# A change to a kernel

A Trainium2 kernel in raw Bass. Each change is traced through the code before it is run; then its result is given, and at the end why.

## The kernel

This version passes the check below.

~~~python
import concourse.bass as bass
from concourse import mybir
F32 = mybir.dt.float32
ALU = mybir.AluOpType
ACT = mybir.ActivationFunctionType
P = 128
QUAD = 32
NF = 27
D = 128
BATCH = 2048
TILES = BATCH // P
PAIRS = TILES // 2
CTX = 16
H1, H2 = 512, 256
C1, C2 = H1 // P, H2 // P
TG = 4
NTG = -(-NF // TG)
SG = 4
RG = 8
ROUNDS = P // (SG * RG)
NJ = NF - 1
JS = 7
def features_of(g):
    return list(range(TG * g, min(TG * g + TG, NF)))
def build(nc, dense_ctx, ids, tables, W1, b1, W2, b2, W3, out):
    ids_tiles = ids.rearrange("(p t) f -> p t f", t=TILES)
    ctx_tiles = dense_ctx.rearrange("(p t) c -> p t c", t=TILES)
    from contextlib import ExitStack
    stack = ExitStack()
    with stack:
        def sb(name, shape, dt=F32):
            return stack.enter_context(nc.sbuf_tensor(name, shape, dt))
        def ps(name, shape):
            return stack.enter_context(nc.psum_tensor(name, shape, F32))
        def sem(name):
            return stack.enter_context(nc.semaphore(name))
        ids_sb = [sb(f"ids_{h}", [P, NF], mybir.dt.int32) for h in range(2)]
        ctx_sb = [sb(f"ctx_{h}", [P, CTX]) for h in range(2)]
        rows = [sb(f"rows_{h}", [P, NF, D]) for h in range(2)]
        embT = [sb(f"embT_{h}", [P, P, QUAD]) for h in range(2)]
        dots = sb("dots", [P, JS, 2 * P])
        w1_sb = sb("w1_sb", [P, JS, H1])
        w2_sb = sb("w2_sb", [P, C1, H2])
        w3_sb = sb("w3_sb", [P, C2])
        b1_sb = sb("b1_sb", [P, C1])
        b2_sb = sb("b2_sb", [P, C2])
        h1_sb = sb("h1_sb", [P, C1, 2 * P])
        h2_sb = sb("h2_sb", [P, C2, 2 * P])
        y_sb = sb("y_sb", [P, TILES])
        ident = sb("ident", [P, P])
        pT = [ps(f"pT_{n}", [P, TG, P]) for n in range(2)]
        pG = [ps(f"pG_{n}", [P, RG, P]) for n in range(2)]
        pM = [ps(f"pM_{n}", [P, 2, 2 * P]) for n in range(2)]
        pY = pM[0][:, 1, 0:2]
        consts_loaded = sem("consts_loaded")
        w1_zeroed = sem("w1_zeroed")
        ident_steps = sem("ident_steps")
        zeroed = sem("zeroed")
        ids_loaded = [sem(f"ids_loaded_{h}") for h in range(2)]
        ctx_loaded = [sem(f"ctx_loaded_{h}") for h in range(2)]
        arrived = [[sem(f"arrived_{h}_{g}") for g in range(NTG)] for h in range(2)]
        rows_free = sem("rows_free")
        tiles_begun = sem("tiles_begun")
        transposed = sem("transposed")
        embT_v = sem("embT_v")
        embT_s = sem("embT_s")
        ctx_copied = sem("ctx_copied")
        multiplied = sem("multiplied")
        dots_v = sem("dots_v")
        dots_s = sem("dots_s")
        h1_summed = sem("h1_summed")
        h1_v, h1_s = sem("h1_v"), sem("h1_s")
        h2_summed = sem("h2_summed")
        h2_v, h2_s = sem("h2_v"), sem("h2_s")
        y_summed = sem("y_summed")
        y_copied = sem("y_copied")
        stored = sem("stored")
        N_CONSTS = (NF - 1) + 1 + 4
        block = stack.enter_context(nc.Block())
        @block.sync
        def _(sp):
            def load_tile(h, i):
                sp.dma_start(ids_sb[h][:, :], ids_tiles[:, 2 * i + h, :]).then_inc(ids_loaded[h], 16)
                sp.dma_start(ctx_sb[h][:, :], ctx_tiles[:, 2 * i + h, :]).then_inc(ctx_loaded[h], 16)
            for h in range(2):
                load_tile(h, 0)
            sp.dma_start(w2_sb[:, :, :], W2.rearrange("(c p) n -> p c n", p=P)).then_inc(consts_loaded, 16)
            sp.dma_start(w3_sb[:, :], W3.rearrange("(c p) o -> p (c o)", p=P),
                         allow_slow_non_contiguous=True).then_inc(consts_loaded, 16)
            sp.dma_start(b1_sb[:, :], b1.rearrange("(c p) -> p c", p=P),
                         allow_slow_non_contiguous=True).then_inc(consts_loaded, 16)
            sp.dma_start(b2_sb[:, :], b2.rearrange("(c p) -> p c", p=P),
                         allow_slow_non_contiguous=True).then_inc(consts_loaded, 16)
            with sp.Fori(1, PAIRS) as i:
                for h in range(2):
                    sp.wait_ge(transposed, 2 * NTG * i + NTG * (h - 1))
                    load_tile(h, i)
            sp.wait_ge(y_copied, PAIRS + 1)
            sp.dma_start(out.rearrange("(p t) o -> p (t o)", t=TILES), y_sb[:, :]).then_inc(stored, 16)
            sp.wait_ge(stored, 16)
        @block.gpsimd
        def _(pool):
            def gather_pair(i, first):
                for h in range(2):
                    if not first:
                        pool.wait_ge(transposed, 2 * NTG * i + NTG * (h - 1))
                        pool.sem_inc(rows_free, 1)
                    pool.wait_ge(ids_loaded[h], 16 * i + 16)
                    pool.sem_inc(tiles_begun, 1)
                    for g in range(NTG):
                        for f in features_of(g):
                            pool.indirect_dma_start(
                                rows[h][:, f, :], None, tables[f],
                                bass.IndirectOffsetOnAxis(ids_sb[h][:, f:f + 1], 0),
                            ).then_inc(arrived[h][g], 16)
            pool.memset(ident[:, :], 0.0).then_inc(ident_steps, 1)
            pool.wait_ge(ident_steps, 1)
            pool.affine_select(out=ident[:, :], in_=ident[:, :], compare_op=ALU.not_equal, fill=1.0,
                               base=0, pattern=[[-1, P]], channel_multiplier=1).then_inc(ident_steps, 1)
            gather_pair(0, True)
            with pool.Fori(1, PAIRS) as i:
                gather_pair(i, False)
        @block.tensor
        def _(pe):
            def transpose_group(h, g, i, first=False):
                n = NTG * h + g
                pe.wait_ge(arrived[h][g], 16 * len(features_of(g)) * (i + 1))
                if n >= 2 or not first:
                    pe.wait_ge((embT_v, embT_s)[n % 2], NTG * i + n // 2)
                for k, f in enumerate(features_of(g)):
                    last = nc.tensor.transpose(pT[n % 2][:, k, :], rows[h][:, f, :], ident[:, :])
                if g == NTG - 1:
                    pe.wait_ge(ctx_loaded[h], 16 * i + 16)
                    last = nc.tensor.transpose(pT[n % 2][0:CTX, TG - 1, :], ctx_sb[h][:, :], ident[:, :])
                last.then_inc(transposed, 1)
            def multiply_round(h, k, i, first=False):
                if k == 0:
                    pe.wait_ge(embT_v, NTG * i + (4, 7)[h])
                    pe.wait_ge(embT_s, NTG * i + (3, 7)[h])
                if not (first and k < 2):
                    pe.wait_ge(dots_v, 2 * ROUNDS * i + ROUNDS * h + k - 1)
                    pe.wait_ge(dots_s, 2 * ROUNDS * i + ROUNDS * h + k - 1)
                for n in range(RG):
                    s = SG * (RG * k + n)
                    last = nc.tensor.matmul(
                        pG[k % 2][:, n, 0:SG * NJ],
                        embT[h][:, s:s + SG, :].rearrange("p s f -> p (s f)"),
                        embT[h][:, s:s + SG, 1:NF], start=True, stop=True)
                last.then_inc(multiplied, 1)
            def layer1(i):
                pe.wait_ge(dots_v, 2 * ROUNDS * (i + 1))
                pe.wait_ge(dots_s, 2 * ROUNDS * (i + 1))
                pe.wait_ge(ctx_copied, 2 * i + 2)
                pe.wait_ge(y_copied, i + 1)
                for c in range(C1):
                    for s in range(JS):
                        last = nc.tensor.matmul(pM[c // 2][:, c % 2, :], w1_sb[:, s, P * c:P * c + P], dots[:, s, :],
                                                start=(s == 0), stop=(s == JS - 1))
                    if c % 2:
                        last.then_inc(h1_summed, 1)
            def layer2(i):
                pe.wait_ge(h1_s, 2 * i + 2)
                pe.wait_ge(h1_v, 2 * i + 2)
                for c in range(C2):
                    for k in range(C1):
                        last = nc.tensor.matmul(pM[c][:, 0, :], w2_sb[:, k, P * c:P * c + P], h1_sb[:, k, :],
                                                start=(k == 0), stop=(k == C1 - 1))
                    last.then_inc(h2_summed, 1)
            def layer3(i):
                pe.wait_ge(h2_s, i + 1)
                pe.wait_ge(h2_v, i + 1)
                for h in range(2):
                    for k in range(C2):
                        last = nc.tensor.matmul(pY[:, h:h + 1], h2_sb[:, k, P * h:P * h + P],
                                                w3_sb[:, k:k + 1], start=(k == 0), stop=(k == C2 - 1))
                last.then_inc(y_summed, 1)
            pe.wait_ge(ident_steps, 2)
            for g in range(NTG):
                transpose_group(0, g, 0, first=True)
            pe.wait_ge(zeroed, 3)
            for g in range(NTG):
                transpose_group(1, g, 0, first=True)
                if g < ROUNDS:
                    multiply_round(0, g, 0, first=True)
            pe.wait_ge(consts_loaded, 16 * N_CONSTS)
            with pe.Fori(1, PAIRS) as i:
                for g in range(NTG):
                    if g == 5:
                        layer2(i - 1)
                    if g == 6:
                        layer3(i - 1)
                    transpose_group(0, g, i)
                    if g < ROUNDS:
                        multiply_round(1, g, i - 1)
                    if g == 4:
                        layer1(i - 1)
                for g in range(NTG):
                    transpose_group(1, g, i)
                    if g < ROUNDS:
                        multiply_round(0, g, i)
            for g in range(ROUNDS):
                multiply_round(1, g, PAIRS - 1)
            layer1(PAIRS - 1)
            layer2(PAIRS - 1)
            layer3(PAIRS - 1)
        def copy_dots(copy, h, k, quadrants, done):
            for q in quadrants:
                for r in range(4):
                    j0, j1 = max(JS * r, 1), min(JS * r + JS, NF)
                    s0 = P * h + SG * RG * k + q
                    last = copy(
                        dots[QUAD * r:QUAD * r + QUAD, j0 - JS * r:j1 - JS * r, s0:s0 + SG * RG - SG + 1:SG]
                        .rearrange("p j n -> p n j"),
                        pG[k % 2][QUAD * q:QUAD * q + QUAD, :, NJ * q + j0 - 1:NJ * q + j1 - 1])
            last.then_inc(done, 1)
        def embT_of(h, g):
            f = features_of(g)
            return embT[h][:, :, f[0]:f[-1] + 1].rearrange("p s f -> p f s")
        @block.vector
        def _(dve):
            def copy_group(h, g, i):
                n = NTG * h + g
                if n % 2 == 0:
                    dve.wait_ge(transposed, 2 * NTG * i + n + 1)
                    if g == NTG - 1:
                        nc.vector.tensor_copy(dots[0:CTX, 0, P * h:P * h + P], pT[0][0:CTX, TG - 1, :])\
                            .then_inc(ctx_copied, 1)
                    nc.vector.tensor_copy(embT_of(h, g), pT[0][:, 0:len(features_of(g)), :]).then_inc(embT_v, 1)
            def copy_round(h, k, i):
                dve.wait_ge(multiplied, 2 * ROUNDS * i + ROUNDS * h + k + 1)
                copy_dots(nc.vector.tensor_copy, h, k, (0, 1), dots_v)
            def relu1(i):
                dve.wait_ge(h1_summed, 2 * i + 2)
                for c in (2, 3):
                    nc.vector.tensor_scalar(h1_sb[:, c, :], pM[1][:, c % 2, :], b1_sb[:, c:c + 1], 0.0, ALU.add, ALU.max)\
                        .then_inc(h1_v, 1)
            def relu2(i):
                dve.wait_ge(h2_summed, C2 * i + 2)
                nc.vector.tensor_scalar(h2_sb[:, 1, :], pM[1][:, 0, :], b2_sb[:, 1:2], 0.0, ALU.add, ALU.max)\
                    .then_inc(h2_v, 1)
            def copy_y(i):
                dve.wait_ge(y_summed, i + 1)
                nc.vector.tensor_copy(y_sb[:, bass.ds(2 * i, 2)], pY).then_inc(y_copied, 1)
            nc.vector.memset(w1_sb[:, :, :], 0.0).then_inc(w1_zeroed, 1)
            nc.vector.memset(embT[0][:, :, NF:QUAD], 0.0).then_inc(zeroed, 1)
            nc.vector.memset(embT[1][:, :, NF:QUAD], 0.0).then_inc(zeroed, 1)
            nc.vector.memset(dots[:, :, :], 0.0).then_inc(zeroed, 1)
            nc.vector.memset(y_sb[:, :], 0.0).then_inc(y_copied, 1)
            dve.wait_ge(zeroed, 3)
            for g in range(NTG):
                copy_group(0, g, 0)
            for g in range(NTG):
                copy_group(1, g, 0)
                if g < ROUNDS:
                    copy_round(0, g, 0)
            dve.wait_ge(consts_loaded, 16 * N_CONSTS)
            with dve.Fori(1, PAIRS) as i:
                for g in range(NTG):
                    if g == 5:
                        relu2(i - 1)
                    if g == 6:
                        copy_y(i - 1)
                    copy_group(0, g, i)
                    if g < ROUNDS:
                        copy_round(1, g, i - 1)
                    if g == 4:
                        relu1(i - 1)
                for g in range(NTG):
                    copy_group(1, g, i)
                    if g < ROUNDS:
                        copy_round(0, g, i)
            for g in range(ROUNDS):
                copy_round(1, g, PAIRS - 1)
            relu1(PAIRS - 1)
            relu2(PAIRS - 1)
            copy_y(PAIRS - 1)
        @block.scalar
        def _(act):
            def copy_group(h, g, i):
                n = NTG * h + g
                if n % 2 == 1:
                    act.wait_ge(transposed, 2 * NTG * i + n + 1)
                    if g == NTG - 1:
                        nc.scalar.copy(dots[0:CTX, 0, P * h:P * h + P], pT[1][0:CTX, TG - 1, :]).then_inc(ctx_copied, 1)
                    nc.scalar.copy(embT_of(h, g), pT[1][:, 0:len(features_of(g)), :]).then_inc(embT_s, 1)
            def copy_round(h, k, i):
                act.wait_ge(multiplied, 2 * ROUNDS * i + ROUNDS * h + k + 1)
                copy_dots(nc.scalar.copy, h, k, (2, 3), dots_s)
            def relu1(i):
                act.wait_ge(h1_summed, 2 * i + 1)
                for c in (0, 1):
                    nc.scalar.activation(h1_sb[:, c, :], pM[0][:, c, :], ACT.Relu, bias=b1_sb[:, c:c + 1]).then_inc(h1_s, 1)
            def relu2(i):
                act.wait_ge(h2_summed, C2 * i + 1)
                nc.scalar.activation(h2_sb[:, 0, :], pM[0][:, 0, :], ACT.Relu, bias=b2_sb[:, 0:1]).then_inc(h2_s, 1)
            act.wait_ge(w1_zeroed, 1)
            for j in range(1, NF):
                r, s, first = j // JS, j % JS, j * (j - 1) // 2
                act.dma_start(w1_sb[QUAD * r:QUAD * r + j, s, :], W1[first:first + j, :]).then_inc(consts_loaded, 16)
            act.dma_start(w1_sb[0:CTX, 0, :], W1[NF * (NF - 1) // 2:, :]).then_inc(consts_loaded, 16)
            act.wait_ge(zeroed, 3)
            for g in range(NTG):
                copy_group(0, g, 0)
            for g in range(NTG):
                copy_group(1, g, 0)
                if g < ROUNDS:
                    copy_round(0, g, 0)
            act.wait_ge(consts_loaded, 16 * N_CONSTS)
            with act.Fori(1, PAIRS) as i:
                for g in range(NTG):
                    if g == 5:
                        relu2(i - 1)
                    copy_group(0, g, i)
                    if g < ROUNDS:
                        copy_round(1, g, i - 1)
                    if g == 4:
                        relu1(i - 1)
                for g in range(NTG):
                    copy_group(1, g, i)
                    if g < ROUNDS:
                        copy_round(0, g, i)
            for g in range(ROUNDS):
                copy_round(1, g, PAIRS - 1)
            relu1(PAIRS - 1)
            relu2(PAIRS - 1)
_TABLES = [f"tbl_{f}" for f in range(NF)]
_INS = ["dense_ctx", "ids", *_TABLES, "W_top1", "b_top1", "W_top2", "b_top2", "W_top3"]
def kernel(**inputs):
    import numpy as _np
    import concourse.bacc as _bacc
    from concourse import mybir as _mybir
    from concourse.bass_utils import run_bass_kernel_spmd as _run
    nc = _bacc.Bacc("TRN2", target_bir_lowering=False, num_devices=1)
    arrays, aps = {}, {}
    for name in _INS:
        a = _np.ascontiguousarray(inputs[name])
        arrays[f"in_{name}_dram"] = a
        aps[name] = nc.dram_tensor(f"in_{name}_dram", a.shape, _mybir.dt.from_np(a.dtype), kind="ExternalInput").ap()
    out = nc.dram_tensor("out_0_dram", (BATCH, 1), _mybir.dt.float32, kind="ExternalOutput").ap()
    build(nc, aps["dense_ctx"], aps["ids"], [aps[t] for t in _TABLES], aps["W_top1"], aps["b_top1"],
          aps["W_top2"], aps["b_top2"], aps["W_top3"], out)
    r = _run(nc, [arrays], core_ids=[0])
    return r.results[0]["out_0_dram"]
~~~

## The check

Each version is built for the chip and then run in the instruction-level simulator with its race detector on. The run must end, and the outputs must be finite and agree with the reference within bounds. A version can fail by a data race, a semaphore race, a deadlock, NaN or inf, wrong values, a read of memory that it has not written, or a refusal by the build. The simulator fills memory that was never written with NaN and refuses most reads of bytes that still belong to an earlier tile.

## Change 1, to the kernel above

~~~diff
--- before.py
+++ after.py
@@ -1,6 +1,9 @@
 import concourse.bass as bass
 from concourse import mybir
 F32 = mybir.dt.float32
+BF16 = mybir.dt.bfloat16
+F16 = mybir.dt.float16
+I32 = mybir.dt.int32
 ALU = mybir.AluOpType
 ACT = mybir.ActivationFunctionType
 P = 128
@@ -13,18 +16,44 @@
 CTX = 16
 H1, H2 = 512, 256
 C1, C2 = H1 // P, H2 // P
-TG = 4
-NTG = -(-NF // TG)
 SG = 4
 RG = 8
 ROUNDS = P // (SG * RG)
 NJ = NF - 1
 JS = 7
-def features_of(g):
-    return list(range(TG * g, min(TG * g + TG, NF)))
+PICKED = (17, 18, 26, 24, 0, 12)
+NPICK = len(PICKED)
+GATHERED = [f for f in range(NF) if f not in PICKED]
+VOCAB = 1000
+VP = 125
+VC = VOCAB // VP
+PARTS = 3
+NHOT = 3
+TG = 4
+GROUPS = [GATHERED[n:n + TG] for n in range(0, len(GATHERED), TG)]
+NTG = len(GROUPS)
+assert len(GROUPS[-1]) + 2 <= TG
+FIRST_TILE = [("rows", 0), ("rows", 1), ("rows", 2), ("rows", 3), ("pick", 0), ("pick", 1),
+              ("rows", 4), ("pick", 2), ("pick", 3), ("rows", 5), ("pick", 4), ("pick", 5)]
+SECOND_TILE = [("rows", g) for g in range(NTG)]
+HALF = (len(FIRST_TILE) + len(SECOND_TILE)) // 2
+HALF_FIRST = len(FIRST_TILE) // 2
+assert 2 * HALF == len(FIRST_TILE) + len(SECOND_TILE) and len(FIRST_TILE) % 2 == 0
+def runs(features):
+    out = []
+    for k, f in enumerate(features):
+        if out and out[-1][1] + out[-1][2] == f:
+            out[-1] = (out[-1][0], out[-1][1], out[-1][2] + 1)
+        else:
+            out.append((k, f, 1))
+    return out
+def emb_count(i, h, kind, k):
+    n = len(FIRST_TILE) + SECOND_TILE.index((kind, k)) if h else FIRST_TILE.index((kind, k))
+    return 2 * HALF * i + n + 1
 def build(nc, dense_ctx, ids, tables, W1, b1, W2, b2, W3, out):
     ids_tiles = ids.rearrange("(p t) f -> p t f", t=TILES)
     ctx_tiles = dense_ctx.rearrange("(p t) c -> p t c", t=TILES)
+    ids_rows = nc.dram_tensor("ids_rows", (NPICK, BATCH), F16, kind="Internal").ap()
     from contextlib import ExitStack
     stack = ExitStack()
     with stack:
@@ -34,10 +63,10 @@
             return stack.enter_context(nc.psum_tensor(name, shape, F32))
         def sem(name):
             return stack.enter_context(nc.semaphore(name))
-        ids_sb = [sb(f"ids_{h}", [P, NF], mybir.dt.int32) for h in range(2)]
-        ctx_sb = [sb(f"ctx_{h}", [P, CTX]) for h in range(2)]
-        rows = [sb(f"rows_{h}", [P, NF, D]) for h in range(2)]
-        embT = [sb(f"embT_{h}", [P, P, QUAD]) for h in range(2)]
+        ids_sb = [sb(f"ids_{h}", [P, NF], I32) for h in range(2)]
+        ctx_sb = sb("ctx_sb", [P, 2, CTX])
+        rows = [sb(f"rows_{h}", [P, len(GATHERED), D]) for h in range(2)]
+        embT = sb("embT", [P, 2 * P, QUAD])
         dots = sb("dots", [P, JS, 2 * P])
         w1_sb = sb("w1_sb", [P, JS, H1])
         w2_sb = sb("w2_sb", [P, C1, H2])
@@ -48,23 +77,44 @@
         h2_sb = sb("h2_sb", [P, C2, 2 * P])
         y_sb = sb("y_sb", [P, TILES])
         ident = sb("ident", [P, P])
-        pT = [ps(f"pT_{n}", [P, TG, P]) for n in range(2)]
+        ids_all = sb("ids_all", [P, TILES, NF], I32)
+        ids_f32 = sb("ids_f32", [P, NPICK, TILES])
+        ids_f16 = sb("ids_f16", [NPICK * TILES, P], F16)
+        ids_bc = sb("ids_bc", [P, NPICK, BATCH], F16)
+        row_of_i32 = sb("row_of_i32", [P, VC], I32)
+        row_of = sb("row_of", [P, VC])
+        table_f32 = [sb(f"table_f32_{n}", [P, VC * D]) for n in range(2)]
+        table_rest = sb("table_rest", [P, VC * D])
+        parts = sb("parts", [P, NPICK, PARTS, VC * D], BF16)
+        hot = sb("hot", [P, NHOT, VC, 2 * P], BF16)
+        pE = [ps(f"pE_{n}", [P, TG, P]) for n in range(2)]
         pG = [ps(f"pG_{n}", [P, RG, P]) for n in range(2)]
         pM = [ps(f"pM_{n}", [P, 2, 2 * P]) for n in range(2)]
         pY = pM[0][:, 1, 0:2]
-        consts_loaded = sem("consts_loaded")
+        pI = pM[0][:, 0, 0:P]
+        w_loaded = sem("w_loaded")
+        ids_all_loaded = sem("ids_all_loaded")
+        ids_cast = sem("ids_cast")
+        ids_turned = sem("ids_turned")
+        ids_f16_made = sem("ids_f16_made")
+        ids_rows_stored = sem("ids_rows_stored")
+        ids_bc_loaded = sem("ids_bc_loaded")
+        row_of_steps = sem("row_of_steps")
+        table_loaded = [sem(f"table_loaded_{n}") for n in range(2)]
+        part_v = sem("part_v")
+        part_s = sem("part_s")
         w1_zeroed = sem("w1_zeroed")
         ident_steps = sem("ident_steps")
         zeroed = sem("zeroed")
         ids_loaded = [sem(f"ids_loaded_{h}") for h in range(2)]
-        ctx_loaded = [sem(f"ctx_loaded_{h}") for h in range(2)]
+        ctx_loaded = sem("ctx_loaded")
         arrived = [[sem(f"arrived_{h}_{g}") for g in range(NTG)] for h in range(2)]
         rows_free = sem("rows_free")
         tiles_begun = sem("tiles_begun")
-        transposed = sem("transposed")
+        hot_made = sem("hot_made")
+        emb_ready = sem("emb_ready")
         embT_v = sem("embT_v")
         embT_s = sem("embT_s")
-        ctx_copied = sem("ctx_copied")
         multiplied = sem("multiplied")
         dots_v = sem("dots_v")
         dots_s = sem("dots_s")
@@ -75,26 +125,48 @@
         y_summed = sem("y_summed")
         y_copied = sem("y_copied")
         stored = sem("stored")
-        N_CONSTS = (NF - 1) + 1 + 4
+        W_DMAS = (NF - 1) + 1 + 4
         block = stack.enter_context(nc.Block())
         @block.sync
         def _(sp):
-            def load_tile(h, i):
+            def load_ids(h, i):
                 sp.dma_start(ids_sb[h][:, :], ids_tiles[:, 2 * i + h, :]).then_inc(ids_loaded[h], 16)
-                sp.dma_start(ctx_sb[h][:, :], ctx_tiles[:, 2 * i + h, :]).then_inc(ctx_loaded[h], 16)
-            for h in range(2):
-                load_tile(h, 0)
-            sp.dma_start(w2_sb[:, :, :], W2.rearrange("(c p) n -> p c n", p=P)).then_inc(consts_loaded, 16)
+            def load_ctx(i):
+                sp.dma_start(ctx_sb[:, :, :], ctx_tiles[:, bass.ds(2 * i, 2), :]).then_inc(ctx_loaded, 16)
+            def load_table(k):
+                sp.dma_start(table_f32[k % 2][0:VP, :], tables[PICKED[k]].rearrange("(p c) d -> p (c d)", c=VC))\
+                  .then_inc(table_loaded[k % 2], 16)
+            load_ids(0, 0)
+            sp.dma_start(ids_all[:, :, :], ids_tiles).then_inc(ids_all_loaded, 16)
+            load_table(0)
+            load_table(1)
+            load_ids(1, 0)
+            load_ctx(0)
+            sp.wait_ge(ids_f16_made, 1)
+            sp.dma_start(ids_rows.rearrange("f (t p) -> (f t) p", p=P), ids_f16[:, :]).then_inc(ids_rows_stored, 16)
+            sp.wait_ge(ids_rows_stored, 16)
+            sp.dma_start(ids_bc[:, :, :], ids_rows.partition_broadcast(P)).then_inc(ids_bc_loaded, 16)
+            for k in range(2, NPICK):
+                sp.wait_ge(part_v, 2 * (k - 2) + 1)
+                sp.wait_ge(part_s, 2 * (k - 2) + 1)
+                load_table(k)
+            sp.wait_ge(w1_zeroed, 1)
+            for j in range(1, NF):
+                r, s, first = j // JS, j % JS, j * (j - 1) // 2
+                sp.dma_start(w1_sb[QUAD * r:QUAD * r + j, s, :], W1[first:first + j, :]).then_inc(w_loaded, 16)
+            sp.dma_start(w1_sb[0:CTX, 0, :], W1[NF * (NF - 1) // 2:, :]).then_inc(w_loaded, 16)
+            sp.dma_start(w2_sb[:, :, :], W2.rearrange("(c p) n -> p c n", p=P)).then_inc(w_loaded, 16)
             sp.dma_start(w3_sb[:, :], W3.rearrange("(c p) o -> p (c o)", p=P),
-                         allow_slow_non_contiguous=True).then_inc(consts_loaded, 16)
+                         allow_slow_non_contiguous=True).then_inc(w_loaded, 16)
             sp.dma_start(b1_sb[:, :], b1.rearrange("(c p) -> p c", p=P),
-                         allow_slow_non_contiguous=True).then_inc(consts_loaded, 16)
+                         allow_slow_non_contiguous=True).then_inc(w_loaded, 16)
             sp.dma_start(b2_sb[:, :], b2.rearrange("(c p) -> p c", p=P),
-                         allow_slow_non_contiguous=True).then_inc(consts_loaded, 16)
+                         allow_slow_non_contiguous=True).then_inc(w_loaded, 16)
             with sp.Fori(1, PAIRS) as i:
                 for h in range(2):
-                    sp.wait_ge(transposed, 2 * NTG * i + NTG * (h - 1))
-                    load_tile(h, i)
+                    sp.wait_ge(emb_ready, emb_count(i - 1, h, "rows", NTG - 1))
+                    load_ids(h, i)
+                load_ctx(i)
             sp.wait_ge(y_copied, PAIRS + 1)
             sp.dma_start(out.rearrange("(p t) o -> p (t o)", t=TILES), y_sb[:, :]).then_inc(stored, 16)
             sp.wait_ge(stored, 16)
@@ -103,17 +175,18 @@
             def gather_pair(i, first):
                 for h in range(2):
                     if not first:
-                        pool.wait_ge(transposed, 2 * NTG * i + NTG * (h - 1))
+                        pool.wait_ge(emb_ready, emb_count(i - 1, h, "rows", NTG - 1))
                         pool.sem_inc(rows_free, 1)
                     pool.wait_ge(ids_loaded[h], 16 * i + 16)
                     pool.sem_inc(tiles_begun, 1)
                     for g in range(NTG):
-                        for f in features_of(g):
+                        for k, f in enumerate(GROUPS[g]):
                             pool.indirect_dma_start(
-                                rows[h][:, f, :], None, tables[f],
+                                rows[h][:, TG * g + k, :], None, tables[f],
                                 bass.IndirectOffsetOnAxis(ids_sb[h][:, f:f + 1], 0),
                             ).then_inc(arrived[h][g], 16)
             pool.memset(ident[:, :], 0.0).then_inc(ident_steps, 1)
+            pool.iota(row_of_i32[:, :], [[1, VC]], base=0, channel_multiplier=VC).then_inc(row_of_steps, 1)
             pool.wait_ge(ident_steps, 1)
             pool.affine_select(out=ident[:, :], in_=ident[:, :], compare_op=ALU.not_equal, fill=1.0,
                                base=0, pattern=[[-1, P]], channel_multiplier=1).then_inc(ident_steps, 1)
@@ -122,35 +195,45 @@
                 gather_pair(i, False)
         @block.tensor
         def _(pe):
-            def transpose_group(h, g, i, first=False):
-                n = NTG * h + g
-                pe.wait_ge(arrived[h][g], 16 * len(features_of(g)) * (i + 1))
+            def bank_free(n, i, first):
                 if n >= 2 or not first:
-                    pe.wait_ge((embT_v, embT_s)[n % 2], NTG * i + n // 2)
-                for k, f in enumerate(features_of(g)):
-                    last = nc.tensor.transpose(pT[n % 2][:, k, :], rows[h][:, f, :], ident[:, :])
-                if g == NTG - 1:
-                    pe.wait_ge(ctx_loaded[h], 16 * i + 16)
-                    last = nc.tensor.transpose(pT[n % 2][0:CTX, TG - 1, :], ctx_sb[h][:, :], ident[:, :])
-                last.then_inc(transposed, 1)
+                    pe.wait_ge((embT_v, embT_s)[n % 2], HALF * i + n // 2)
+            def transpose_group(h, g, n, i, first=False):
+                pe.wait_ge(arrived[h][g], 16 * len(GROUPS[g]) * (i + 1))
+                bank_free(n, i, first)
+                for k in range(len(GROUPS[g])):
+                    last = nc.tensor.transpose(pE[n % 2][:, k, :], rows[h][:, TG * g + k, :], ident[:, :])
+                if g == NTG - 1 and h == 1:
+                    pe.wait_ge(ctx_loaded, 16 * i + 16)
+                    for k in range(2):
+                        last = nc.tensor.transpose(pE[n % 2][0:CTX, TG - 2 + k, :], ctx_sb[:, k, :], ident[:, :])
+                last.then_inc(emb_ready, 1)
+            def pick(k, n, i, first=False):
+                pe.wait_ge(hot_made, NPICK * i + k + 1)
+                bank_free(n, i, first)
+                for c in range(VC):
+                    for part in range(PARTS):
+                        last = nc.tensor.matmul(
+                            pE[n % 2][:, 0:2, :].rearrange("p a b -> p (a b)"), parts[0:VP, k, part, D * c:D * c + D],
+                            hot[0:VP, k % NHOT, c, :], start=(c + part == 0), stop=(c == VC - 1 and part == PARTS - 1))
+                last.then_inc(emb_ready, 1)
             def multiply_round(h, k, i, first=False):
                 if k == 0:
-                    pe.wait_ge(embT_v, NTG * i + (4, 7)[h])
-                    pe.wait_ge(embT_s, NTG * i + (3, 7)[h])
+                    pe.wait_ge(embT_v, HALF * i + (HALF_FIRST, HALF)[h])
+                    pe.wait_ge(embT_s, HALF * i + (HALF_FIRST, HALF)[h])
                 if not (first and k < 2):
                     pe.wait_ge(dots_v, 2 * ROUNDS * i + ROUNDS * h + k - 1)
                     pe.wait_ge(dots_s, 2 * ROUNDS * i + ROUNDS * h + k - 1)
                 for n in range(RG):
-                    s = SG * (RG * k + n)
+                    s = P * h + SG * (RG * k + n)
                     last = nc.tensor.matmul(
                         pG[k % 2][:, n, 0:SG * NJ],
-                        embT[h][:, s:s + SG, :].rearrange("p s f -> p (s f)"),
-                        embT[h][:, s:s + SG, 1:NF], start=True, stop=True)
+                        embT[:, s:s + SG, :].rearrange("p s f -> p (s f)"),
+                        embT[:, s:s + SG, 1:NF], start=True, stop=True)
                 last.then_inc(multiplied, 1)
             def layer1(i):
                 pe.wait_ge(dots_v, 2 * ROUNDS * (i + 1))
                 pe.wait_ge(dots_s, 2 * ROUNDS * (i + 1))
-                pe.wait_ge(ctx_copied, 2 * i + 2)
                 pe.wait_ge(y_copied, i + 1)
                 for c in range(C1):
                     for s in range(JS):
@@ -174,30 +257,38 @@
                         last = nc.tensor.matmul(pY[:, h:h + 1], h2_sb[:, k, P * h:P * h + P],
                                                 w3_sb[:, k:k + 1], start=(k == 0), stop=(k == C2 - 1))
                 last.then_inc(y_summed, 1)
+            def first_tile(i, first):
+                for n, (kind, k) in enumerate(FIRST_TILE):
+                    if kind == "rows":
+                        transpose_group(0, k, n, i, first)
+                        if not first and k < ROUNDS:
+                            multiply_round(1, k, i - 1)
+                    else:
+                        pick(k, n, i, first)
+            def second_tile(i, first):
+                for g in range(NTG):
+                    transpose_group(1, g, len(FIRST_TILE) + g, i, first)
+                    if g == 0 and not first:
+                        layer1(i - 1)
+                    if 1 <= g <= ROUNDS:
+                        multiply_round(0, g - 1, i, first)
+                    if g == 2 and not first:
+                        layer2(i - 1)
+                    if g == 3 and not first:
+                        layer3(i - 1)
             pe.wait_ge(ident_steps, 2)
-            for g in range(NTG):
-                transpose_group(0, g, 0, first=True)
-            pe.wait_ge(zeroed, 3)
-            for g in range(NTG):
-                transpose_group(1, g, 0, first=True)
-                if g < ROUNDS:
-                    multiply_round(0, g, 0, first=True)
-            pe.wait_ge(consts_loaded, 16 * N_CONSTS)
+            pe.wait_ge(ids_cast, 1)
+            nc.tensor.transpose(pI[0:NPICK * TILES, :], ids_f32[:, :, :].rearrange("p f t -> p (f t)"), ident[:, :])\
+                .then_inc(ids_turned, 1)
+            pe.wait_ge(part_v, 2 * NPICK)
+            pe.wait_ge(part_s, 2 * NPICK)
+            first_tile(0, True)
+            pe.wait_ge(zeroed, 2)
+            second_tile(0, True)
+            pe.wait_ge(w_loaded, 16 * W_DMAS)
             with pe.Fori(1, PAIRS) as i:
-                for g in range(NTG):
-                    if g == 5:
-                        layer2(i - 1)
-                    if g == 6:
-                        layer3(i - 1)
-                    transpose_group(0, g, i)
-                    if g < ROUNDS:
-                        multiply_round(1, g, i - 1)
-                    if g == 4:
-                        layer1(i - 1)
-                for g in range(NTG):
-                    transpose_group(1, g, i)
-                    if g < ROUNDS:
-                        multiply_round(0, g, i)
+                first_tile(i, False)
+                second_tile(i, False)
             for g in range(ROUNDS):
                 multiply_round(1, g, PAIRS - 1)
             layer1(PAIRS - 1)
@@ -213,19 +304,32 @@
                         .rearrange("p j n -> p n j"),
                         pG[k % 2][QUAD * q:QUAD * q + QUAD, :, NJ * q + j0 - 1:NJ * q + j1 - 1])
             last.then_inc(done, 1)
-        def embT_of(h, g):
-            f = features_of(g)
-            return embT[h][:, :, f[0]:f[-1] + 1].rearrange("p s f -> p f s")
+        def copy_embeddings(copy, bank, h, kind, k, done):
+            if kind == "pick":
+                f = PICKED[k]
+                last = copy(embT[:, :, f], bank[:, 0:2, :].rearrange("p a b -> p (a b)"))
+            else:
+                if h == 1 and k == NTG - 1:
+                    copy(dots[0:CTX, 0, :], bank[0:CTX, TG - 2:TG, :].rearrange("p a b -> p (a b)"))
+                for at, f, count in runs(GROUPS[k]):
+                    last = copy(embT[:, P * h:P * h + P, f:f + count].rearrange("p s f -> p f s"),
+                                bank[:, at:at + count, :])
+            last.then_inc(done, 1)
         @block.vector
         def _(dve):
-            def copy_group(h, g, i):
-                n = NTG * h + g
+            def copy_bank(h, n, kind, k, i):
                 if n % 2 == 0:
-                    dve.wait_ge(transposed, 2 * NTG * i + n + 1)
-                    if g == NTG - 1:
-                        nc.vector.tensor_copy(dots[0:CTX, 0, P * h:P * h + P], pT[0][0:CTX, TG - 1, :])\
-                            .then_inc(ctx_copied, 1)
-                    nc.vector.tensor_copy(embT_of(h, g), pT[0][:, 0:len(features_of(g)), :]).then_inc(embT_v, 1)
+                    dve.wait_ge(emb_ready, 2 * HALF * i + n + 1)
+                    copy_embeddings(nc.vector.tensor_copy, pE[0], h, kind, k, embT_v)
+            def make_hot(k, i, first):
+                if k >= NHOT:
+                    dve.wait_ge(emb_ready, emb_count(i, 0, "pick", k - NHOT))
+                elif not first:
+                    dve.wait_ge(emb_ready, emb_count(i - 1, 0, "pick", k + NHOT * ((NPICK - 1 - k) // NHOT)))
+                for c in range(VC):
+                    last = nc.vector.tensor_scalar(hot[0:VP, k % NHOT, c, :], ids_bc[0:VP, k, bass.ds(2 * P * i, 2 * P)],
+                                                   row_of[0:VP, c:c + 1], None, ALU.is_equal)
+                last.then_inc(hot_made, 1)
             def copy_round(h, k, i):
                 dve.wait_ge(multiplied, 2 * ROUNDS * i + ROUNDS * h + k + 1)
                 copy_dots(nc.vector.tensor_copy, h, k, (0, 1), dots_v)
@@ -241,34 +345,55 @@
             def copy_y(i):
                 dve.wait_ge(y_summed, i + 1)
                 nc.vector.tensor_copy(y_sb[:, bass.ds(2 * i, 2)], pY).then_inc(y_copied, 1)
+            def first_tile(i, first):
+                if first:
+                    make_hot(0, i, first)
+                    make_hot(1, i, first)
+                for n, (kind, k) in enumerate(FIRST_TILE):
+                    if kind == "pick" and k + 2 < NPICK:
+                        make_hot(k + 2, i, first)
+                    copy_bank(0, n, kind, k, i)
+                    if kind == "rows" and not first and k < ROUNDS:
+                        copy_round(1, k, i - 1)
+                        if k % 2:
+                            make_hot(k // 2, i, first)
+            def second_tile(i, first):
+                for g in range(NTG):
+                    copy_bank(1, len(FIRST_TILE) + g, "rows", g, i)
+                    if g == 0 and not first:
+                        relu1(i - 1)
+                    if 1 <= g <= ROUNDS:
+                        copy_round(0, g - 1, i)
+                    if g == 2 and not first:
+                        relu2(i - 1)
+                    if g == 3 and not first:
+                        copy_y(i - 1)
+            dve.wait_ge(ids_all_loaded, 16)
+            for k, f in enumerate(PICKED):
+                last = nc.vector.tensor_copy(ids_f32[:, k, :], ids_all[:, :, f])
+            last.then_inc(ids_cast, 1)
+            dve.wait_ge(row_of_steps, 1)
+            nc.vector.tensor_copy(row_of[:, :], row_of_i32[:, :]).then_inc(row_of_steps, 1)
             nc.vector.memset(w1_sb[:, :, :], 0.0).then_inc(w1_zeroed, 1)
-            nc.vector.memset(embT[0][:, :, NF:QUAD], 0.0).then_inc(zeroed, 1)
-            nc.vector.memset(embT[1][:, :, NF:QUAD], 0.0).then_inc(zeroed, 1)
+            nc.vector.memset(embT[:, :, NF:QUAD], 0.0).then_inc(zeroed, 1)
             nc.vector.memset(dots[:, :, :], 0.0).then_inc(zeroed, 1)
             nc.vector.memset(y_sb[:, :], 0.0).then_inc(y_copied, 1)
-            dve.wait_ge(zeroed, 3)
-            for g in range(NTG):
-                copy_group(0, g, 0)
-            for g in range(NTG):
-                copy_group(1, g, 0)
-                if g < ROUNDS:
-                    copy_round(0, g, 0)
-            dve.wait_ge(consts_loaded, 16 * N_CONSTS)
+            for k in range(NPICK):
+                table = table_f32[k % 2][0:VP, :]
+                dve.wait_ge(part_s, 2 * k + 1)
+                nc.vector.tensor_tensor(table_rest[0:VP, :], table, parts[0:VP, k, 0, :], ALU.subtract)\
+                    .then_inc(part_v, 1)
+                dve.wait_ge(part_s, 2 * k + 2)
+                nc.vector.tensor_tensor(parts[0:VP, k, 2, :], table_rest[0:VP, :], parts[0:VP, k, 1, :], ALU.subtract)\
+                    .then_inc(part_v, 1)
+            dve.wait_ge(row_of_steps, 2)
+            dve.wait_ge(ids_bc_loaded, 16)
+            first_tile(0, True)
+            second_tile(0, True)
+            dve.wait_ge(w_loaded, 16 * W_DMAS)
             with dve.Fori(1, PAIRS) as i:
-                for g in range(NTG):
-                    if g == 5:
-                        relu2(i - 1)
-                    if g == 6:
-                        copy_y(i - 1)
-                    copy_group(0, g, i)
-                    if g < ROUNDS:
-                        copy_round(1, g, i - 1)
-                    if g == 4:
-                        relu1(i - 1)
-                for g in range(NTG):
-                    copy_group(1, g, i)
-                    if g < ROUNDS:
-                        copy_round(0, g, i)
+                first_tile(i, False)
+                second_tile(i, False)
             for g in range(ROUNDS):
                 copy_round(1, g, PAIRS - 1)
             relu1(PAIRS - 1)
@@ -276,13 +401,10 @@
             copy_y(PAIRS - 1)
         @block.scalar
         def _(act):
-            def copy_group(h, g, i):
-                n = NTG * h + g
+            def copy_bank(h, n, kind, k, i):
                 if n % 2 == 1:
-                    act.wait_ge(transposed, 2 * NTG * i + n + 1)
-                    if g == NTG - 1:
-                        nc.scalar.copy(dots[0:CTX, 0, P * h:P * h + P], pT[1][0:CTX, TG - 1, :]).then_inc(ctx_copied, 1)
-                    nc.scalar.copy(embT_of(h, g), pT[1][:, 0:len(features_of(g)), :]).then_inc(embT_s, 1)
+                    act.wait_ge(emb_ready, 2 * HALF * i + n + 1)
+                    copy_embeddings(nc.scalar.copy, pE[1], h, kind, k, embT_s)
             def copy_round(h, k, i):
                 act.wait_ge(multiplied, 2 * ROUNDS * i + ROUNDS * h + k + 1)
                 copy_dots(nc.scalar.copy, h, k, (2, 3), dots_s)
@@ -293,32 +415,34 @@
             def relu2(i):
                 act.wait_ge(h2_summed, C2 * i + 1)
                 nc.scalar.activation(h2_sb[:, 0, :], pM[0][:, 0, :], ACT.Relu, bias=b2_sb[:, 0:1]).then_inc(h2_s, 1)
-            act.wait_ge(w1_zeroed, 1)
-            for j in range(1, NF):
-                r, s, first = j // JS, j % JS, j * (j - 1) // 2
-                act.dma_start(w1_sb[QUAD * r:QUAD * r + j, s, :], W1[first:first + j, :]).then_inc(consts_loaded, 16)
-            act.dma_start(w1_sb[0:CTX, 0, :], W1[NF * (NF - 1) // 2:, :]).then_inc(consts_loaded, 16)
-            act.wait_ge(zeroed, 3)
-            for g in range(NTG):
-                copy_group(0, g, 0)
-            for g in range(NTG):
-                copy_group(1, g, 0)
-                if g < ROUNDS:
-                    copy_round(0, g, 0)
-            act.wait_ge(consts_loaded, 16 * N_CONSTS)
+            def first_tile(i, first):
+                for n, (kind, k) in enumerate(FIRST_TILE):
+                    copy_bank(0, n, kind, k, i)
+                    if kind == "rows" and not first and k < ROUNDS:
+                        copy_round(1, k, i - 1)
+            def second_tile(i, first):
+                for g in range(NTG):
+                    copy_bank(1, len(FIRST_TILE) + g, "rows", g, i)
+                    if g == 0 and not first:
+                        relu1(i - 1)
+                    if 1 <= g <= ROUNDS:
+                        copy_round(0, g - 1, i)
+                    if g == 2 and not first:
+                        relu2(i - 1)
+            act.wait_ge(ids_turned, 1)
+            nc.scalar.copy(ids_f16[:, :], pI[0:NPICK * TILES, :]).then_inc(ids_f16_made, 1)
+            for k in range(NPICK):
+                act.wait_ge(table_loaded[k % 2], 16 * (k // 2) + 16)
+                nc.scalar.copy(parts[0:VP, k, 0, :], table_f32[k % 2][0:VP, :]).then_inc(part_s, 1)
+                act.wait_ge(part_v, 2 * k + 1)
+                nc.scalar.copy(parts[0:VP, k, 1, :], table_rest[0:VP, :]).then_inc(part_s, 1)
+            act.wait_ge(zeroed, 2)
+            first_tile(0, True)
+            second_tile(0, True)
+            act.wait_ge(w_loaded, 16 * W_DMAS)
             with act.Fori(1, PAIRS) as i:
-                for g in range(NTG):
-                    if g == 5:
-                        relu2(i - 1)
-                    copy_group(0, g, i)
-                    if g < ROUNDS:
-                        copy_round(1, g, i - 1)
-                    if g == 4:
-                        relu1(i - 1)
-                for g in range(NTG):
-                    copy_group(1, g, i)
-                    if g < ROUNDS:
-                        copy_round(0, g, i)
+                first_tile(i, False)
+                second_tile(i, False)
             for g in range(ROUNDS):
                 copy_round(1, g, PAIRS - 1)
             relu1(PAIRS - 1)
~~~

### Trace

1. The diff, in its order.
- Constants: PICKED (6 tables), GATHERED, GROUPS, FIRST_TILE, SECOND_TILE, `runs`, `emb_count`.
- Buffers: DRAM `ids_rows`; one `ctx_sb`; one `embT` of 256 samples; `ids_all`, `ids_f32`, `ids_f16`, `ids_bc`, `row_of`, `table_f32`, `table_rest`, `parts`, `hot`. `pE` replaces `pT`, and `pI` aliases `pM[0]`.
- Semaphores: `emb_ready` replaces `transposed`; `ctx_copied` goes; `zeroed` now ends at 2.
- SP: loads tables, bounces ids through DRAM, loads the weights.
- Pool: iota, gathers by GROUPS.
- PE: `pick` matmuls, new order of groups, rounds and layers.
- DVE and ACT: table split, `make_hot`, bank copies in the new order.

2. Constants. GATHERED has 21 entries: [1-4], [5-8], [9,10,11,13], [14,15,16,19], [20-23], [25], so NTG = 6. FIRST_TILE has 12 entries, SECOND_TILE 6, HALF = 9, HALF_FIRST = 6. Even n goes to DVE and odd n to ACT: 6 each in the first tile and 3 each in the second, matching 6 and 9 in `multiply_round`.

3. Space. New buffers per partition: 1728 + 384 + 256 + 24576 + 64 + 8192 + 4096 + 36864 + 12288 = 88448 bytes. `rows` takes 21504, `embT` 32768, `w1_sb` 14336, `dots` 7168, and the others about 11 KB. The total is near 171 KiB, below the roughly 208 KiB usable. PSUM: 2 banks pE, 4 pG, 2 pM, which is 8.

4. Ids path. `ids_f32[p,k,t]` is transposed to `pI[16k+t, p]`, 96 rows. `ids_f16` goes to `ids_rows[f, 128t+p]`, and SP waits `ids_rows_stored` 16 before reading it back. Columns 256i to 256i+255 of `ids_bc` are then tiles 2i and 2i+1, the column order of `embT`. Ids below 1000 are exact in fp16. The first later write to `pM[0]` is `layer1(0)`, behind `dots_s`, which ACT raises after its copy of `pI`.

5. Table path. "(p c) d -> p (c d)" with c = 8 puts row 8p+c on partition p, and iota gives the same 8p+c. It needs 1000 rows in each picked table; the inputs are not printed. `row_of` is written by DVE after `row_of_steps` 1 and read after 2.

6. Split. For k = 0, ACT writes part 0 (part_s 1), DVE writes `table_rest` (part_v 1), ACT writes part 1 (part_s 2), and DVE writes part 2 (part_v 2). Does SP overwrite `table_f32[0]` early at k = 2? It waits part_v 1 and part_s 1, after both readers. `table_rest` for k = 1 is rewritten after part_s 3, so ACT's read is over; the other reader is DVE's preceding subtract, an earlier entry of the strict FIFO queue. Its cross-instruction read-after-write, the case the Trainium skill's VectorE page warns about, goes through ACT's wait and part_s 2k+2. Three bf16 parts carry the fp32 value nearly whole.

7. `hot` slots. In pair 0, `make_hot(3)` waits emb_ready 5, which pick 0 (n = 4) raises; `make_hot(4)` waits 6, `make_hot(5)` waits 8. In pair i, slots 0, 1 and 2 wait for picks 3, 4 and 5 of pair i-1, their last users. `hot_made` is 6i+k+1 and the making order is 0 to 5. Closed.

8. Could the picks deadlock? DVE reaches `make_hot(3)` at n = 5 with banks n = 0, 2, 4 copied. PE's pick 0 needs hot_made 1 and embT_v 2, both met. Pick 1 needs embT_s 2 from ACT's n = 1 and 3. `make_hot(5)` at n = 8 needs pick 2 (n = 7), which needs embT_s 3 from n = 5 and hot_made 3. Nothing circular.

9. `pE` banks. `bank_free` waits 9i + n//2. For n = 12 in pair 1 that is 15: nine from pair 0, then n = 0 to 10 even. For n = 0 it is 9, covering n = 16. A pick writes 256 columns in one bank with one start, and no other group is open there.

10. A pick writes both halves of `embT`. Does it hit tile 1 of pair i-1 while `multiply_round(1, k, i-1)` reads it? Those four rounds follow rows 0 to 3, before pick 0 on PE. The Trainium skill's TensorE page states that matmuls start and complete in program order, so emb_ready 18i+5 follows them. Row copies in the first tile touch samples 0 to 127, whose rounds ended at g = 4 of the previous second tile; second-tile copies start after all rounds of tile 1. Closed.

11. Context. Only n = 17 transposes it, into slots 2 and 3; group [25] uses slot 0. ACT copies 16 by 256 into `dots` slot 0. The removed `ctx_copied` wait: `layer1(i)` waits `dots_s` 8(i+1), whose increments follow that copy in ACT's FIFO. Overwriting is safe, because emb_ready 18i+18 follows `layer1(i-1)` at g = 0. `load_ctx(i)` follows emb_ready 18i, after the transposes.

12. The removed `dve.wait_ge(zeroed, 3)`: DVE's first write to `dots` waits `multiplied` 1, and PE raised that after `zeroed` 2. The `embT` memset covers features 27 to 31 only, apart from all copies. `y_sb`'s memset is behind `y_copied` 1 at `layer1`. All of features 0 to 26 are filled before the first round.

13. Layers. `layer1(i-1)` at g = 0 needs dots 8i, made in the first tile. `layer2` at g = 2 needs relu1, which DVE and ACT run at g = 0. `layer3` at g = 3 needs relu2 at g = 2, after `copy_round(0,1)`, whose round PE issues before `layer2`. `copy_y` runs at g = 3 after round 2. All can advance.

14. Reloads. SP and Pool wait 18(i-1)+10 and 18(i-1)+18, the last rows group of each tile; that implies every gather of the tile arrived, so `ids_sb` and `rows` are free. Startup: ACT waits PE's id transpose, which needs only `ident` and `ids_cast`; SP then supplies tables 2 to 5, after which PE's waits for `part_v` 12 and `part_s` 12 are met. `w1_zeroed` precedes the weight DMAs, 31 in all.

15. Operands. Iota is on GpSimd into SBUF. `hot` and `parts` are both bf16 on 125 partitions; PSUM reads are by DVE and ACT, and no narrow PSUM write appears. The riskiest new access is the pick copy into the second half of `embT`, closed by PE order before emb_ready 18i+5. The forecast is a pass, with table height and same-engine reuse of `table_rest` as the residual doubts.

Verdict before the run: it passes the check (chance of passing: 85 in 100).

### Result

The version failed with a data race.

~~~text
RaceCondition: Single-core race (core 0)
WRITE(table_rest) without proper synchronization with prior op READ(table_rest) which is DVE instruction #13, but this WRITE is only synchronized with DVE instructions through #12.
Prior Instruction I-1246 : DVE TensorTensor wait:S[part_s]>=2 out=[dt.bfloat16@parts_set+2048:[[18432, 125], [1, 1024]]] in=[dt.float32@table_rest_set:[[1024, 125], [1, 1024]], dt.bfloat16@parts_set+1024:[[18432, 125], [1, 1024]]] op=AluOpType.subtract  update:S[part_v]++1
Current Instruction I-1248 : DVE TensorTensor wait:S[part_s]>=3 out=[dt.float32@table_rest_set:[[1024, 125], [1, 1024]]] in=[dt.float32@table_f32_1_set:[[1024, 125], [1, 1024]], dt.bfloat16@parts_set+3072:[[18432, 125], [1, 1024]]] op=AluOpType.subtract  update:S[part_v]++1
~~~

## Trying a fix

The current instruction, I-1248, is the `table_rest` write for k = 1, waiting part_s >= 3. The prior one, I-1246, is DVE instruction #13: the k = 0 subtract that reads `table_rest` into part 2 after part_s >= 2. ACT raises part_s 3 after its wait for part_v 1 and its copy of table 1, so it carries DVE's progress only through #12, the first subtract. Nothing waits for part_v 2, raised by #13. The change's table split loop set this off by reusing one buffer; on DVE, queue order alone does not cover one compute instruction's read followed by a later one's rewrite. With one `table_rest` buffer, the repair must order each later first subtract after part_v 2k. A wait on DVE itself supplies that directly for all six tables. The bank, `hot` and `table_f32` reuses already go through semaphores.

~~~diff
--- before.py
+++ after.py
@@ -381,4 +381,6 @@
             for k in range(NPICK):
                 table = table_f32[k % 2][0:VP, :]
+                if k:
+                    dve.wait_ge(part_v, 2 * k)
                 dve.wait_ge(part_s, 2 * k + 1)
                 nc.vector.tensor_tensor(table_rest[0:VP, :], table, parts[0:VP, k, 0, :], ALU.subtract)\
~~~

Before table k, DVE has raised part_v exactly 2k times, so the wait is reachable and covers the preceding part 2 subtract. It adds no buffer or increment and cannot form a cycle: those earlier increments need only ACT's copies of table k - 1. The later counts stay 12 and 12. The remaining risk is a fault hidden behind this early stop, in the id broadcast, the picks or the reordered layers; their recounted waits show none, so a pass is likely. Chance of passing: 86 in 100.

The patched version passed the check.

The run confirms that a wait for the reader's own completion removes the race and that no second fault was hidden; the patched version was not run on a chip. The patch cures the fault and adds only an order between adjacent tables' subtracts on DVE. "for all six tables" is loose: `if k:` places the wait before five of them, and the first needs none. Two alternating `table_rest` buffers would also do.

## Why change 1 failed

The check does not accept queue order on DVE between one compute instruction's read and a later one's overwrite; the message itself shows that for this pair. Nothing protected these lines before the change, because `table_rest` is new with it.

Chip harm is unclear. The Trainium skill's VectorE page measures stale data for a same-engine read-after-write, which is the other direction, and draws the last input as consumed before the next op issues, yet says an unheld op starts earlier. That corruption is unlikely is an inference, not a measurement.

The trace in hindsight. Step 6 went wrong. It reached the exact pair, `table_rest` rewritten after `part_s` 3 with DVE's own subtract as the other reader, and closed it with "an earlier entry of the strict FIFO queue". Queue order was taken for completion order without looking for a semaphore.

The two other users of these buffers did have semaphores: ACT's read of `table_rest` through `part_s` 2, and SP's reload through `part_v` and `part_s` 1. That contrast was visible in the same step.

Step 15 named `table_rest` reuse as a residual doubt, yet forecast a pass. The counts recomputed here hold: 88448 bytes of new buffers, six groups, HALF = 9, and `emb_ready` 18(i-1)+10 and 18(i-1)+18.

To carry over. When a raw kernel reuses a single scratch buffer across loop trips on one engine, find the semaphore value that the last reader, or a later compute instruction of its engine, raises, and check that a wait before the next overwrite covers it, directly or through another engine. A wait for another engine's increment on a compute instruction covers that engine's own compute up to the increment and what that engine had itself waited for before it.
